# A change to a kernel

A Trainium2 kernel in Tile for eight cores. Each change is traced through the code before it is run; then its result is given, and at the end why.

## The inputs

From the reference program:

~~~python
kernel_name = 'mk_seq_postln_d1_jaxref_r4_b9217c'
_drawn_inputs = setup_float32
def setup_float32(seed: int=0):
    np.random.seed(seed)
    _w = jnp.asarray
    def _L0_attn_setup():
        import jax, jax.numpy as jnp
        import numpy as np
        B, S, D = (2, 512, 1024)
        NH, NKV = (32, 8)
        HD = D // NH
        NREP = NH // NKV
        SCALE = HD ** (-0.5)
        key = jax.random.key(0)
        kx, kq, kk, kv, ko = jax.random.split(key, 5)
        s = 0.02
        return {'x': jax.random.normal(kx, (B, S, D), dtype=jnp.float32), 'wq': jax.random.normal(kq, (D, NH * HD), dtype=jnp.float32) * s, 'wk': jax.random.normal(kk, (D, NKV * HD), dtype=jnp.float32) * s, 'wv': jax.random.normal(kv, (D, NKV * HD), dtype=jnp.float32) * s, 'wo': jax.random.normal(ko, (NH * HD, D), dtype=jnp.float32) * s}
    _L0_attn_in = _L0_attn_setup()
    def _L0_ffn_setup():
        import jax, jax.numpy as jnp
        import numpy as np
        B, S, IN, OUT = (4, 512, 1024, 1024)
        E, K, R = (8, 2, 16)
        CAP_FACTOR = 3.0
        ALPHA = 1.0 / R
        LN_EPS = 1e-05
        key = jax.random.key(0)
        ks = jax.random.split(key, 6)
        return {'x': jax.random.normal(ks[0], (B, S, IN), dtype=jnp.float32), 'weight': jax.random.normal(ks[1], (OUT, IN), dtype=jnp.float32) * 0.02, 'lora_A': jax.random.normal(ks[2], (E, IN, R), dtype=jnp.float32) / np.sqrt(R), 'lora_B': jax.random.normal(ks[3], (E, R, OUT), dtype=jnp.float32) * 0.02, 'gw1': jax.random.normal(ks[4], (4 * E, IN), dtype=jnp.float32) * 0.02, 'gb1': jnp.zeros((4 * E,), dtype=jnp.float32), 'ln_gamma': jnp.ones((4 * E,), dtype=jnp.float32), 'ln_beta': jnp.zeros((4 * E,), dtype=jnp.float32), 'gw2': jax.random.normal(ks[5], (E, 4 * E), dtype=jnp.float32) * 0.02, 'gb2': jnp.zeros((E,), dtype=jnp.float32)}
    _L0_ffn_in = _L0_ffn_setup()
    _d = {'L0_attn_x': _L0_attn_in['x'], 'L0_attn_wq': _L0_attn_in['wq'], 'L0_attn_wk': _L0_attn_in['wk'], 'L0_attn_wv': _L0_attn_in['wv'], 'L0_attn_wo': _L0_attn_in['wo'], 'L0_ffn_weight': _L0_ffn_in['weight'], 'L0_ffn_lora_A': _L0_ffn_in['lora_A'], 'L0_ffn_lora_B': _L0_ffn_in['lora_B'], 'L0_ffn_gw1': _L0_ffn_in['gw1'], 'L0_ffn_gb1': _L0_ffn_in['gb1'], 'L0_ffn_ln_gamma': _L0_ffn_in['ln_gamma'], 'L0_ffn_ln_beta': _L0_ffn_in['ln_beta'], 'L0_ffn_gw2': _L0_ffn_in['gw2'], 'L0_ffn_gb2': _L0_ffn_in['gb2']}
    _x0 = _d['L0_attn_x']
    _d['L0_attn_x'] = jax.random.normal(jax.random.fold_in(jax.random.key(0), 1), (2, 2048, 1024), dtype=_x0.dtype)
    del _x0
    return _d
def setup_float32(seed=0):
    import zlib
    import numpy as np
    out = dict(_drawn_inputs(seed))
    spreads = {'L0_ffn_gb1': (0.0, 0.8),
     'L0_ffn_ln_gamma': (1.0, 0.6),
     'L0_ffn_ln_beta': (0.0, 0.8),
     'L0_ffn_gb2': (0.0, 0.369)}
    factors = {'L0_attn_wq': 5.303,
     'L0_attn_wk': 5.276,
     'L0_ffn_lora_A': 3.626,
     'L0_ffn_lora_B': 3.624,
     'L0_ffn_gw1': 4.077,
     'L0_ffn_gw2': 4.125}
    for name, (base, spread) in spreads.items():
        noise = np.random.default_rng([zlib.crc32(name.encode()), seed]).standard_normal(out[name].shape)
        drawn = base * np.exp(spread * noise) if base else spread * noise
        out[name] = jnp.asarray(drawn.astype(out[name].dtype))
    for name, factor in factors.items():
        out[name] = (out[name] * factor).astype(out[name].dtype)
    return out
def setup_inputs():
    return {k: jnp.asarray(v).astype(jnp.bfloat16) for k, v in setup_float32(0).items()}
~~~

## The kernel

This version passes the check below.

~~~python
from contextlib import ExitStack
import ml_dtypes
import numpy as np
import concourse.bass as bass
import concourse.tile as tile
from concourse import mybir
from concourse.libnrt import (
    PhysicalAddress,
    get_dma_mask_from_physical,
    logical_to_physical_core_id,
)
BF = mybir.dt.bfloat16
F32 = mybir.dt.float32
HF = mybir.dt.float16
ALU = mybir.AluOpType
ACTF = mybir.ActivationFunctionType
SHIFT = 28.0
SCALE = 32.0 ** -0.5
CAP = 1536.0
EPS = 1e-5
NODE = 128
def input_shard_spec():
    return {"L0_attn_x": ("core_a", None, None)}
def phys_table(slot):
    return [logical_to_physical_core_id(lg, slot, trn_type="TRN2") for lg in range(NODE)]
def engines_for(ps, pd, n, taken):
    free = get_dma_mask_from_physical(ps, pd) & ~taken
    mine = [e for e in range(16) if free >> e & 1][:n]
    assert len(mine) == n
    return sum(1 << e for e in mine)
def kernel(tc, ins, outs):
    nc = tc.nc
    x = ins["L0_attn_x"]
    out = outs[0]
    tabs = [phys_table(0), phys_table(1)]
    n_arms = NODE if tabs[0] == tabs[1] else 4 * NODE
    ET = mybir.EngineType
    def arms():
        for arm in tc.SwitchCoreId([ET.Pool], n=n_arms):
            table = tabs[arm.node_id_4 & 1]
            me = arm.pa.phys
            lg = table.index(me)
            rank = lg % 8
            yield rank, me, [table[lg - rank + r] for r in range(8)]
    with ExitStack() as ctx:
        cp = ctx.enter_context(tc.sbuf_pool(name="consts", bufs=1))
        st = ctx.enter_context(tc.sbuf_pool(name="small", bufs=3))
        pid = nc.sync.partition_id()
        zr = ctx.enter_context(tc.sbuf_pool(name="zr", bufs=2))
        ptp = ctx.enter_context(tc.sbuf_pool(name="ptp", bufs=4))
        fin = ctx.enter_context(tc.sbuf_pool(name="fin", bufs=2))
        wT = cp.tile([128, 8, 1024], BF, name="wT")
        q1 = ctx.enter_context(tc.sbuf_pool(name="q1", bufs=1))
        scp = ctx.enter_context(tc.psum_pool(name="scp", bufs=3))
        op_ = ctx.enter_context(tc.psum_pool(name="op", bufs=1))
        mp = ctx.enter_context(tc.psum_pool(name="mp", bufs=1))
        coll_stack = ctx.enter_context(ExitStack())
        ident_np = np.zeros((128, 160), np.float32)
        ident_np[np.arange(128), np.arange(128)] = 1
        ident_np[np.arange(128), 128 + np.arange(128) % 32] = 1
        mask_np = np.zeros((4, 128, 128), np.float32)
        p = np.arange(128)
        for j in range(4):
            for qq in range(32):
                ok = (p % 32 < qq) | ((p % 32 == qq) & (p // 32 <= j))
                for r in range(4):
                    mask_np[j, 32 * r + qq] = np.where(ok, 0.0, -1e30)
        ident_d = nc.inline_tensor(ident_np.astype(ml_dtypes.bfloat16), name="ident_c")
        mask_d = nc.inline_tensor(mask_np.astype(ml_dtypes.bfloat16), name="mask_c")
        ident2 = cp.tile([128, 160], BF, name="ident2")
        ident, istk = ident2[:, 0:128], ident2[:, 128:160]
        mask = cp.tile([128, 128], BF, name="mask")
        identh = cp.tile([128, 128], HF, name="identh")
        ms = tc.manual_schedule(engines={ET.PE, ET.Activation, ET.DVE, ET.SP})
        ms.__enter__()
        xs = cp.tile([128, 4, 1024], BF, name="xs")
        xv = x[0].rearrange("(t i j) d -> i t j d", t=4, i=128, j=4)
        jr = pid % 4
        nc.scalar.dma_start(out=ident2[:], in_=ident_d[:])
        nc.vector.tensor_copy(identh[:], ident2[:, 0:128])
        for t in range(4):
            nc.sync.dma_start(out=xs[:, t], in_=xv[:, t, bass.ds(jr, 1), :].rearrange("i j d -> i (j d)"))
        wk = q1.tile([128, 8, 256], BF, name="wk", offset=0)
        wv = q1.tile([128, 8, 256], BF, name="wv", offset=4096)
        wq = q1.tile([128, 8, 1024], BF, name="wq", offset=8192)
        wo = cp.tile([128, 8, 1024], BF, name="wo")
        wn = q1.tile([128, 8, 1024], BF, name="wn", offset=49152)
        nc.scalar.dma_start(out=wk[:], in_=ins["L0_attn_wk"].rearrange("(k p) n -> p k n", p=128))
        nc.scalar.dma_start(out=wv[:], in_=ins["L0_attn_wv"].rearrange("(k p) n -> p k n", p=128))
        wqv = ins["L0_attn_wq"].rearrange("(k p) n -> p k n", p=128)
        nc.sync.dma_start(out=wq[:, :, 0:512], in_=wqv[:, :, 0:512])
        nc.sync.dma_start(out=mask[:], in_=mask_d[bass.ds(jr, 1)].rearrange("o p q -> (o p) q"))
        nc.sync.dma_start(out=wq[:, :, 512:1024], in_=wqv[:, :, 512:1024])
        wqp = q1.tile([128, 8, 8, 128], BF, name="wqp", offset=65536)
        ag = cp.tile([128, 8, 160], BF, name="ag")
        gw1n = cp.tile([32, 1024], BF, name="gw1n")
        lb = cp.tile([128, 1024], BF, name="lb")
        gv = cp.tile([1, 360], BF, name="gv")
        onesr = cp.tile([1, 128], BF, name="onesr")
        nc.gpsimd.memset(onesr[:], 1.0)
        ones32 = cp.tile([128, 32], BF, name="ones32")
        nc.gpsimd.memset(ones32[:], 1.0)
        onesf = cp.tile([1, 128], F32, name="onesf")
        nc.gpsimd.memset(onesf[:], 1.0)
        onesc = cp.tile([128, 1], F32, name="onesc")
        nc.gpsimd.memset(onesc[:], 1.0)
        mhalf = cp.tile([128, 1], F32, name="mhalf")
        nc.gpsimd.memset(mhalf[:], -0.5)
        iota8 = cp.tile([128, 8], F32, name="iota8")
        for e in range(8):
            nc.gpsimd.memset(iota8[:, e:e + 1], float(e))
        xT = q1.tile([128, 8, 512], BF, name="xT", offset=24576)
        kown = q1.tile([128, 2, 512], HF, name="kown", offset=40960)
        vown = q1.tile([128, 4, 256], HF, name="vown", offset=43008)
        KT = q1.tile([128, 4, 2, 512], HF, name="KT", offset=32768)
        V = cp.tile([128, 4, 4, 256], HF, name="V")
        qT = cp.tile([128, 8, 512], HF, name="qT")
        flip = [0]
        def evac(o, i):
            flip[0] ^= 1
            if flip[0]:
                return nc.vector.tensor_copy(o, i)
            return nc.scalar.copy(o, i)
        for t in range(4):
            ps = scp.tile([128, 2, 8, 128], BF, tag="s")
            for k in range(8):
                nc.tensor.transpose(ps[:, k // 4, k % 4], xs[:, t, 128 * k:128 * k + 128], ident)
            evac(xT[:, 0:4, 128 * t:128 * t + 128], ps[:, 0, 0:4])
            evac(xT[:, 4:8, 128 * t:128 * t + 128], ps[:, 1, 0:4])
        ps = scp.tile([128, 2, 512], F32, tag="s")
        for g in range(2):
            for k in range(8):
                nc.tensor.matmul(ps[:, g], lhsT=wk[:, k, 128 * g:128 * g + 128], rhs=xT[:, k], start=(k == 0), stop=(k == 7))
            evac(kown[:, g], ps[:, g])
        coll = tc.collective(replica_groups=[list(range(8))], shared_outs=[KT[:], V[:]], sems=3)
        cc = coll.__enter__()
        passed = cc.remote_sem_update_broadcast(cc.sems[2]).ins
        def quad_send(pairs, sem):
            for rank, me, phys in arms():
                b, jme = rank // 4, rank % 4
                taken, tr = 0, []
                for jd in range(4):
                    pd = phys[4 * b + jd]
                    eng = engines_for(me, pd, 4, taken)
                    taken |= eng
                    pa = PhysicalAddress.from_phys(pd)
                    lst = pairs(jme)
                    for n, (src, dst) in enumerate(lst):
                        es = [e for e in range(16) if eng >> e & 1]
                        per = 4 // len(lst)
                        m = sum(1 << e for e in es[per * n:per * n + per])
                        tr.append(bass.RemoteDMATransfer(
                            dma_engine_mask=m, srcs=[src],
                            dsts=[bass.Dst(dst, rid=pa.rid, pnc=pa.pnc, write_sem=sem.sem)],
                            alu_op=bass.HOSTGEN_ALU_COPY))
                cc.remote_dma_fused(tr)
        quad_send(lambda jme: [(kown[:], KT[:, jme])], cc.sems[0])
        for a2 in range(2):
            ps = scp.tile([128, 2, 512], F32, tag="s")
            for i in range(2):
                a = 2 * a2 + i
                for k in range(8):
                    nc.tensor.matmul(ps[:, i, 0:256], lhsT=xT[:, k, 128 * a:128 * a + 128], rhs=wv[:, k], start=(k == 0), stop=(k == 7))
                vlast = evac(vown[:, a], ps[:, i, 0:256])
        quad_send(lambda jme: [(vown[32 * s:32 * s + 32], V[32 * jme:32 * jme + 32, s]) for s in range(4)], cc.sems[1])
        cc.wait_inc(cc.sems[0], 16, acquire=[KT[:]])
        cc.wait_inc(cc.sems[1], 16, acquire=[V[:]])
        cc.wait_inc(cc.sems[2], passed.remote_sem_inc(), acquire=[V[:]])
        coll.__exit__(None, None, None)
        def late(d):
            tc.add_manual_dep(d.ins, vlast.ins.name, mybir.DependencyInfo(mybir.DependencyClass.Sync, mybir.DependencyReason.DATA), reason="after the projections' loads")
        wnv = ins["L0_ffn_weight"].rearrange("(k p) n -> p k n", p=128)
        wov = ins["L0_attn_wo"].rearrange("(g r u d) n -> g u r d n", g=2, r=4, u=4, d=32)
        first = nc.sync.dma_start(out=gw1n[:], in_=ins["L0_ffn_gw1"][:, :])
        late(first)
        nc.sync.dma_start(out=gv[:, 0:32], in_=ins["L0_ffn_gb1"][:].unsqueeze(0))
        nc.sync.dma_start(out=gv[:, 32:64], in_=ins["L0_ffn_ln_gamma"][:].unsqueeze(0))
        nc.sync.dma_start(out=gv[:, 64:96], in_=ins["L0_ffn_ln_beta"][:].unsqueeze(0))
        nc.sync.dma_start(out=gv[:, 96:104], in_=ins["L0_ffn_gb2"][:].unsqueeze(0))
        nc.sync.dma_start(out=gv[:, 104:360], in_=ins["L0_ffn_gw2"].rearrange("e f -> (e f)").unsqueeze(0))
        for e in range(8):
            nc.sync.dma_start(out=ag[:, :, 16 * e:16 * e + 16], in_=ins["L0_ffn_lora_A"][e].rearrange("(k p) r -> p k r", p=128))
        nc.sync.dma_start(out=wn[:, 0:4], in_=wnv[:, 0:4])
        nc.sync.dma_start(out=wn[:, 4:8], in_=wnv[:, 4:8])
        for g in range(2):
            for u in range(4):
                for r in range(4):
                    nc.sync.dma_start(out=wo[32 * r:32 * r + 32, g * 4 + u], in_=wov[g, u, r])
        nc.sync.dma_start(out=lb[:], in_=ins["L0_ffn_lora_B"].rearrange("e r o -> (e r) o"))
        KX = cp.tile([128, 2, 4, 4, 4, 32], HF, name="KX")
        def kx(g, a):
            nc.vector.tensor_copy(
                KX[:, g, a],
                KT[:, :, g, 128 * a:128 * a + 128].rearrange("p j (s c) -> p s j c", s=4))
        def permute(c):
            g, u = c // 4, c % 4
            nc.vector.tensor_copy(
                wqp[:, :, c].rearrange("p k (r d) -> p k r d", r=4),
                wq[:, :, 512 * g:512 * g + 512].rearrange("p k (r u d) -> p u k r d", r=4, u=4, d=32)[:, u])
        def q_chunk(c, pool=None):
            ps = (mp.tile([128, 512], F32, tag="m", name="qps"))
            for k in range(8):
                nc.tensor.matmul(ps[:], lhsT=wqp[:, k, c], rhs=xT[:, k], start=(k == 0), stop=(k == 7))
                if k in (1, 3, 5):
                    yield 450
            nc.vector.tensor_copy(qT[:, c], ps[:])
            yield 450
        for c in range(2):
            permute(c)
            ps = scp.tile([128, 2, 512], F32, tag="s")
            for k in range(8):
                nc.tensor.matmul(ps[:, 0], lhsT=wqp[:, k, c], rhs=xT[:, k], start=(k == 0), stop=(k == 7))
            evac(qT[:, c], ps[:, 0])
        for a in range(2):
            kx(0, a)
        attn = cp.tile([128, 3, 8, 128], HF, name="attn")
        z2 = q1.tile([128, 4, 1024], F32, name="z2", offset=65536)
        tmps = cp.tile([128, 4, 128], F32, name="tmps")
        oh = cp.tile([128, 4, 2, 8], F32, name="oh")
        G = cp.tile([128, 4, 2, 8], F32, name="G")
        gb = cp.tile([128, 360], F32, name="gb")
        OFF = {0: 0, 1: 128, 2: 224, 3: 288}
        def gate_setup():
            pst = mp.tile([128, 8, 32], BF, tag="m")
            for k in range(8):
                nc.tensor.transpose(pst[:, k], gw1n[:, 128 * k:128 * k + 128], ident2[0:32, 0:32])
            nc.vector.tensor_copy(ag[:, :, 128:160], pst[:])
            yield 500
            psg = mp.tile([128, 512], F32, tag="m")
            nc.tensor.matmul(psg[:, 0:360], lhsT=onesr[:], rhs=gv[:], start=True, stop=True)
            nc.vector.tensor_copy(gb[:], psg[:, 0:360])
            yield 200
        def wt_all():
            for k in range(8):
                ps = mp.tile([128, 8, 128], BF, tag="m")
                for o in range(8):
                    nc.tensor.transpose(ps[:, o], wn[:, o, 128 * k:128 * k + 128], ident)
                    if o == 3:
                        yield 250
                nc.vector.tensor_copy(wT[:, k].rearrange("p (o c) -> p o c", o=8), ps[:])
                yield 250
        def rstd_of(var, pool, tag):
            v = pool.tile([128, 1], F32, tag=tag + "v")
            nc.gpsimd.tensor_scalar(v[:], var, EPS, None, op0=ALU.add)
            r = pool.tile([128, 1], F32, tag=tag + "r")
            nc.gpsimd.tensor_tensor(r[:], v[:], mhalf[:], op=ALU.pow)
            return r
        def epilogue(t, slot):
            aT = attn[:, slot]
            z = zr.tile([128, 1024], F32, tag="z")
            stats = st.tile([128, 2, 6], F32, tag="stats")
            for h in range(2):
                sl = slice(512 * h, 512 * h + 512)
                ps = mp.tile([128, 512], F32, tag="m")
                nc.tensor.matmul(ps[:], lhsT=ident, rhs=xs[:, t, sl], start=True, stop=False)
                for c in range(8):
                    nc.tensor.matmul(ps[:], lhsT=aT[:, c], rhs=wo[:, c, sl], start=False, stop=(c == 7))
                    if c in (1, 3, 5):
                        yield 450
                nc.vector.bn_stats(stats[:, h], ps[:])
                nc.vector.tensor_copy(z[:, sl], ps[:])
                yield 450
            mv = st.tile([128, 2], F32, tag="mv")
            nc.vector.bn_aggr(mv[:], stats[:])
            r = rstd_of(mv[:, 1:2], st, "r1")
            y = zr.tile([128, 1024], HF, tag="y")
            yield 0
            nc.vector.tensor_scalar(y[:], z[:], mv[:, 0:1], r[:], op0=ALU.subtract, op1=ALU.mult)
            yield 0
            ps = mp.tile([128, 8, 128], HF, tag="m")
            for c in range(8):
                nc.tensor.transpose(ps[:, c], y[:, 128 * c:128 * c + 128], identh[:])
                if c == 3:
                    yield 250
            yT = zr.tile([128, 8, 128], HF, tag="yT")
            nc.vector.tensor_copy(yT[:], ps[:])
            yield 250
            ps = mp.tile([128, 512], F32, tag="m")
            for c in range(8):
                nc.tensor.matmul(ps[:, 0:160], lhsT=yT[:, c], rhs=ag[:, c], start=(c == 0), stop=(c == 7))
            nc.vector.tensor_copy(tmps[:, t], ps[:, 0:128])
            h1 = st.tile([128, 32], F32, tag="h1")
            nc.vector.tensor_add(h1[:], ps[:, 128:160], gb[:, 0:32])
            yield 600
            hs = st.tile([128, 6], F32, tag="hs")
            nc.vector.bn_stats(hs[:], h1[:])
            hm = st.tile([128, 2], F32, tag="hm")
            nc.vector.bn_aggr(hm[:], hs[:])
            hr = rstd_of(hm[:, 1:2], st, "r2")
            yield 0
            h2 = st.tile([128, 32], F32, tag="h2")
            nc.vector.tensor_scalar(h2[:], h1[:], hm[:, 0:1], hr[:], op0=ALU.subtract, op1=ALU.mult)
            nc.vector.tensor_mul(h2[:], h2[:], gb[:, 32:64])
            nc.vector.tensor_add(h2[:], h2[:], gb[:, 64:96])
            nc.vector.tensor_scalar(h2[:], h2[:], 0.0, None, op0=ALU.max)
            hw = st.tile([128, 8, 32], F32, tag="hw")
            nc.vector.tensor_mul(hw[:], h2[:].unsqueeze(1).to_broadcast([128, 8, 32]), gb[:, 104:360].rearrange("p (e f) -> p e f", e=8))
            ga = st.tile([128, 8], F32, tag="ga")
            nc.vector.reduce_sum(ga[:], hw[:], axis=mybir.AxisListType.X)
            nc.vector.tensor_add(ga[:], ga[:], gb[:, 96:104])
            mx = st.tile([128, 8], F32, tag="mx")
            mi = st.tile([128, 8], mybir.dt.uint32, tag="mi")
            nc.vector.max_with_indices(mx[:], mi[:], ga[:])
            mf = st.tile([128, 2], F32, tag="mf")
            nc.vector.tensor_copy(mf[:], mi[:, 0:2])
            yield 0
            for k in range(2):
                nc.vector.tensor_scalar(oh[:, t, k], iota8[:], mf[:, k:k + 1], None, op0=ALU.is_equal)
            dv = st.tile([128, 1], F32, tag="dv")
            nc.vector.tensor_sub(dv[:], mx[:, 1:2], mx[:, 0:1])
            ex = st.tile([128, 1], F32, tag="ex")
            nc.scalar.activation(ex[:], dv[:], ACTF.Exp)
            yield 0
            den = st.tile([128, 1], F32, tag="den")
            nc.vector.tensor_scalar(den[:], ex[:], 1.0, 16.0, op0=ALU.add, op1=ALU.mult)
            gg = st.tile([128, 2], F32, tag="gg")
            nc.vector.reciprocal(gg[:, 0:1], den[:])
            nc.vector.tensor_mul(gg[:, 1:2], gg[:, 0:1], ex[:])
            for k in range(2):
                nc.vector.tensor_scalar(G[:, t, k], oh[:, t, k], gg[:, k:k + 1], None, op0=ALU.mult)
            yield 0
            for h in range(2):
                sl = slice(512 * h, 512 * h + 512)
                ps = mp.tile([128, 512], F32, tag="m")
                nc.tensor.matmul(ps[:], lhsT=identh[:], rhs=y[:, sl], start=True, stop=False)
                for c in range(8):
                    nc.tensor.matmul(ps[:], lhsT=yT[:, c], rhs=wT[:, c, sl], start=False, stop=(c == 7))
                    if c in (1, 3, 5):
                        yield 450
                nc.vector.tensor_copy(z2[:, t, sl], ps[:])
                yield 450
        fill = []
        def pump(budget):
            while fill and budget > 0:
                try:
                    budget -= next(fill[0])
                    if budget > 0 and budget < 300:
                        break
                except StopIteration:
                    fill.pop(0)
        def scores(t, c, a):
            g, diag = c // 4, a == t
            A = scp.tile([128, 2, 512], F32, tag="s")
            B = scp.tile([128, 2, 512], F32, tag="s")
            SS = [A, A, B, B]
            off = OFF if diag else {s: 128 * s for s in range(4)}
            W = 320 if diag else 512
            for s in range(4):
                lo = 32 * s if diag else 0
                for r in range(4):
                    rows = slice(32 * r, 32 * r + 32)
                    nc.tensor.matmul(
                        SS[r][:, r % 2, off[s]:off[s] + 128 - lo],
                        lhsT=KX[rows, g, a, s].rearrange("p j c -> p (j c)"),
                        rhs=qT[rows, c, 128 * t + lo:128 * t + 128], start=(s == 0), stop=(s == 3 and not diag), skip_group_check=True)
            if diag:
                for s in range(4):
                    for r in range(4):
                        rows = slice(32 * r, 32 * r + 32)
                        nc.tensor.matmul(SS[r][:, r % 2, off[s]:off[s] + 32], lhsT=mask[rows], rhs=istk[rows],
                                         start=False, stop=(s == 3), skip_group_check=True)
            P = ptp.tile([128, 4, 512], BF, tag="P")
            nc.scalar.activation(P[:, 0:2, 0:W], A[:, :, 0:W], ACTF.Exp, bias=-SHIFT, scale=SCALE)
            nc.scalar.activation(P[:, 2:4, 0:W], B[:, :, 0:W], ACTF.Exp, bias=-SHIFT, scale=SCALE)
            return P
        otile = {}
        def values(t, c, a, P, slot):
            g, diag = c // 4, a == t
            off = OFF if diag else {s: 128 * s for s in range(4)}
            if a == 0:
                otile[t] = op_.tile([128, 2, 256], F32, tag="O", name="O")
            O = otile[t]
            for s in range(4):
                lo = 32 * s if diag else 0
                for r in range(4):
                    rows = slice(32 * r, 32 * r + 32)
                    kv = 32 * (4 * g + r)
                    nc.tensor.matmul(O[rows, 0, lo:128], lhsT=V[:, s, a, kv:kv + 32], rhs=P[:, r, off[s]:off[s] + 128 - lo],
                                     start=(a == 0 and s == 0), stop=False, skip_group_check=True)
                for r in range(4):
                    rows = slice(32 * r, 32 * r + 32)
                    nc.tensor.matmul(O[rows, 1, lo:128], lhsT=ones32[:], rhs=P[:, r, off[s]:off[s] + 128 - lo],
                                     start=False, stop=(diag and s == 3), skip_group_check=True)
            if diag:
                rc = st.tile([128, 128], F32, tag="rc")
                nc.vector.reciprocal(rc[:], O[:, 1, 0:128])
                nc.vector.tensor_mul(attn[:, slot, c], O[:, 0, 0:128], rc[:])
        def chain(*gens):
            for g_ in gens:
                yield from g_
        def kx_gen(g, a):
            kx(g, a)
            yield 0
        seq = []
        for c in range(8):
            seq.append((0, c, 0))
            seq += [(1, c, 0), (1, c, 1)]
        for t in (2, 3):
            for c in range(8):
                seq += [(t, c, a) for a in range(t + 1)]
        prev = None
        for n, (t, c, a) in enumerate(seq):
            P = scores(t, c, a)
            if prev is not None:
                values(*prev)
                if prev[0:3] == (1, 7, 1):
                    fill.append(epilogue(0, 0))
                    fill.append(epilogue(1, 1))
                if prev[0:3] == (2, 7, 2):
                    fill.append(epilogue(2, 2))
            if t == 0:
                for _ in chain(*[f for f in fill]):
                    pass
                fill.clear()
                if c + 2 < 8:
                    permute(c + 2)
                    fill.append(q_chunk(c + 2))
                if c == 2:
                    kx(1, 0)
                    kx(1, 1)
                if c == 4:
                    for g in range(2):
                        kx(g, 2)
                if c == 5:
                    for g in range(2):
                        kx(g, 3)
                if c == 6:
                    fill.append(gate_setup())
                if c == 7:
                    fill.append(wt_all())
            pump(900)
            prev = (t, c, a, P, t % 3)
        values(*prev)
        fill.append(epilogue(3, 0))
        while fill:
            pump(900)
        crow = cp.tile([1, 16], F32, name="crow")
        call = cp.tile([1, 8, 16], F32, name="call")
        ps = mp.tile([1, 512], F32, tag="m")
        nc.tensor.matmul(ps[:, 0:64], lhsT=onesc[:], rhs=oh[:].rearrange("p t k e -> p (t k e)"), start=True, stop=True)
        nc.vector.reduce_sum(crow[:], ps[:, 0:64].rearrange("p (t k) -> p k t", t=4), axis=mybir.AxisListType.X)
        with tc.collective(replica_groups=[list(range(8))], shared_outs=[call[:]], sems=1) as cc2:
            inc = cc2.remote_dma_broadcast_einops(call[:], crow[:], remote_sem=cc2.sems[0], repeat="R p f -> S p R f")
            cc2.wait_inc(cc2.sems[0], inc, acquire=[call[:]])
        ps = mp.tile([128, 512], F32, tag="m")
        nc.tensor.matmul(ps[:, 0:128], lhsT=onesf[:], rhs=call[:].rearrange("p r f -> p (r f)"), start=True, stop=True)
        cnt = st.tile([128, 16], F32, tag="cnt")
        nc.vector.reduce_sum(cnt[:], ps[:, 0:128].rearrange("p (r f) -> p f r", r=8), axis=mybir.AxisListType.X)
        al = st.tile([128, 16], F32, tag="al")
        nc.vector.tensor_scalar(al[:], cnt[:], CAP, None, op0=ALU.is_le)
        w2 = cp.tile([128, 4, 16], F32, name="w2")
        nc.vector.tensor_mul(w2[:], G[:].rearrange("p t k e -> p t (k e)"), al[:].unsqueeze(1).to_broadcast([128, 4, 16]))
        w = cp.tile([128, 4, 8], F32, name="w")
        nc.vector.tensor_add(w[:], w2[:, :, 0:8], w2[:, :, 8:16])
        ms.__exit__(None, None, None)
        R = [q1.tile([128, 8, 1024], BF, name=f"R{t}", offset=16384 * t) for t in range(4)]
        os_ = []
        for t in range(4):
            tw = fin.tile([128, 8, 16], BF, tag="tw")
            nc.vector.tensor_mul(tw[:], tmps[:, t].rearrange("p (e r) -> p e r", e=8), w[:, t].unsqueeze(2).to_broadcast([128, 8, 16]))
            ps = mp.tile([128, 1024], BF, tag="m")
            nc.tensor.transpose(ps[:, 0:128], tw[:].rearrange("p e r -> p (e r)"), ident)
            twT = fin.tile([128, 128], BF, tag="twT")
            nc.vector.tensor_copy(twT[:], ps[:, 0:128])
            stats = st.tile([128, 2, 6], F32, tag="stats")
            plt = scp.tile([128, 2, 512], F32, tag="s")
            for h in range(2):
                sl = slice(512 * h, 512 * h + 512)
                pl = plt[:, h]
                nc.tensor.matmul(pl, lhsT=twT[:], rhs=lb[:, sl], start=True, stop=True)
                nc.vector.tensor_add(z2[:, t, sl], pl, z2[:, t, sl])
                nc.vector.bn_stats(stats[:, h], z2[:, t, sl])
            mv = st.tile([128, 2], F32, tag="mv")
            nc.vector.bn_aggr(mv[:], stats[:])
            r = rstd_of(mv[:, 1:2], st, "r1")
            o = xs[:, t]
            nc.vector.tensor_scalar(o, z2[:, t], mv[:, 0:1], r[:], op0=ALU.subtract, op1=ALU.mult)
            os_.append(o)
        ov = out.rearrange("b (t i j) d -> b j t i d", t=4, i=128, j=4)
        with tc.collective(replica_groups=[list(range(8))], shared_outs=[r[:] for r in R], sems=4) as cc3:
            for t in range(4):
                for rank, me, phys in arms():
                    pa = PhysicalAddress.from_phys(phys[0])
                    m = get_dma_mask_from_physical(me, phys[0])
                    cc3.remote_dma_fused([bass.RemoteDMATransfer(
                        dma_engine_mask=m, srcs=[os_[t]],
                        dsts=[bass.Dst(R[t][:, rank], rid=pa.rid, pnc=pa.pnc, write_sem=cc3.sems[t].sem)],
                        alu_op=bass.HOSTGEN_ALU_COPY)])
            for rank, me, phys in arms():
                if rank == 0:
                    for t in range(4):
                        n = sum(bin(get_dma_mask_from_physical(p, phys[0])).count("1") for p in phys)
                        cc3.wait_inc(cc3.sems[t], n, acquire=[R[t][:]])
        p0 = nc.sync.partition_id()
        with tc.If(p0 == 0):
            for t in range(4):
                for r in range(8):
                    nc.sync.dma_start(out=ov[r // 4, r % 4, t], in_=R[t][:, r])
~~~

## The check

Each version is built for the chip and then run in the instruction-level simulator with its race detector on. The run must end, and the outputs must be finite and agree with the reference within bounds. A version can fail by a data race, a semaphore race, a deadlock, NaN or inf, wrong values, a read of memory that it has not written, or a refusal by the build. The simulator fills memory that was never written with NaN and refuses most reads of bytes that still belong to an earlier tile. Tile gives a tile its slot at its first write; tiles of one tag take their slots in the order in which the code first writes them, while other ready work may be reordered; a deadlock over slots is found when the kernel is built. The race detector takes semaphore waits and drains, with what follows from them, as order. Queue order serves between TensorE's matmuls and transposes, except in the row-tile case below; on another engine it does not order a compute instruction's write after an earlier compute instruction's read, whatever the distance. It also counts as data races, when nothing orders them, two engines on one PSUM bank and 32-partition quadrant, reads included; two matmuls from different row tiles of one tiling mode into one bank and quadrant; and two Pool instructions in which different Q7 cores both read or both write the same 16 partitions, the cores being counted from each operand's start partition. A wait on an engine's compute instruction covers its earlier compute instructions. Most reads of SBUF or PSUM bytes last written under another tensor's name are refused, padding included.

## Change 1, to the kernel above

~~~diff
--- before.py
+++ after.py
@@ -76,18 +76,22 @@
         xs = cp.tile([128, 4, 1024], BF, name="xs")
         xv = x[0].rearrange("(t i j) d -> i t j d", t=4, i=128, j=4)
         jr = pid % 4
-        nc.scalar.dma_start(out=ident2[:], in_=ident_d[:])
-        nc.vector.tensor_copy(identh[:], ident2[:, 0:128])
-        for t in range(4):
-            nc.sync.dma_start(out=xs[:, t], in_=xv[:, t, bass.ds(jr, 1), :].rearrange("i j d -> i (j d)"))
         wk = q1.tile([128, 8, 256], BF, name="wk", offset=0)
         wv = q1.tile([128, 8, 256], BF, name="wv", offset=4096)
         wq = q1.tile([128, 8, 1024], BF, name="wq", offset=8192)
         wo = cp.tile([128, 8, 1024], BF, name="wo")
         wn = q1.tile([128, 8, 1024], BF, name="wn", offset=49152)
-        nc.scalar.dma_start(out=wk[:], in_=ins["L0_attn_wk"].rearrange("(k p) n -> p k n", p=128))
-        nc.scalar.dma_start(out=wv[:], in_=ins["L0_attn_wv"].rearrange("(k p) n -> p k n", p=128))
+        nc.scalar.dma_start(out=ident2[:], in_=ident_d[:])
+        nc.vector.tensor_copy(identh[:], ident2[:, 0:128])
         wqv = ins["L0_attn_wq"].rearrange("(k p) n -> p k n", p=128)
+        def load_x(t):
+            nc.sync.dma_start(out=xs[:, t], in_=xv[:, t, bass.ds(jr, 1), :].rearrange("i j d -> i (j d)"))
+        load_x(0)
+        load_x(1)
+        nc.sync.dma_start(out=wv[:], in_=ins["L0_attn_wv"].rearrange("(k p) n -> p k n", p=128))
+        load_x(2)
+        load_x(3)
+        nc.sync.dma_start(out=wk[:], in_=ins["L0_attn_wk"].rearrange("(k p) n -> p k n", p=128))
         nc.sync.dma_start(out=wq[:, :, 0:512], in_=wqv[:, :, 0:512])
         nc.sync.dma_start(out=mask[:], in_=mask_d[bass.ds(jr, 1)].rearrange("o p q -> (o p) q"))
         nc.sync.dma_start(out=wq[:, :, 512:1024], in_=wqv[:, :, 512:1024])
@@ -110,9 +114,9 @@
         for e in range(8):
             nc.gpsimd.memset(iota8[:, e:e + 1], float(e))
         xT = q1.tile([128, 8, 512], BF, name="xT", offset=24576)
-        kown = q1.tile([128, 2, 512], HF, name="kown", offset=40960)
+        kown = [q1.tile([128, 512], HF, name=f"kown{g}", offset=40960 + 1024 * g) for g in range(2)]
         vown = q1.tile([128, 4, 256], HF, name="vown", offset=43008)
-        KT = q1.tile([128, 4, 2, 512], HF, name="KT", offset=32768)
+        KT = [q1.tile([128, 4, 512], HF, name=f"KT{g}", offset=32768 + 4096 * g) for g in range(2)]
         V = cp.tile([128, 4, 4, 256], HF, name="V")
         qT = cp.tile([128, 8, 512], HF, name="qT")
         flip = [0]
@@ -121,20 +125,9 @@
             if flip[0]:
                 return nc.vector.tensor_copy(o, i)
             return nc.scalar.copy(o, i)
-        for t in range(4):
-            ps = scp.tile([128, 2, 8, 128], BF, tag="s")
-            for k in range(8):
-                nc.tensor.transpose(ps[:, k // 4, k % 4], xs[:, t, 128 * k:128 * k + 128], ident)
-            evac(xT[:, 0:4, 128 * t:128 * t + 128], ps[:, 0, 0:4])
-            evac(xT[:, 4:8, 128 * t:128 * t + 128], ps[:, 1, 0:4])
-        ps = scp.tile([128, 2, 512], F32, tag="s")
-        for g in range(2):
-            for k in range(8):
-                nc.tensor.matmul(ps[:, g], lhsT=wk[:, k, 128 * g:128 * g + 128], rhs=xT[:, k], start=(k == 0), stop=(k == 7))
-            evac(kown[:, g], ps[:, g])
-        coll = tc.collective(replica_groups=[list(range(8))], shared_outs=[KT[:], V[:]], sems=3)
+        coll = tc.collective(replica_groups=[list(range(8))], shared_outs=[KT[0][:], KT[1][:], V[:]], sems=4)
         cc = coll.__enter__()
-        passed = cc.remote_sem_update_broadcast(cc.sems[2]).ins
+        passed = cc.remote_sem_update_broadcast(cc.sems[3]).ins
         def quad_send(pairs, sem):
             for rank, me, phys in arms():
                 b, jme = rank // 4, rank % 4
@@ -154,21 +147,38 @@
                             dsts=[bass.Dst(dst, rid=pa.rid, pnc=pa.pnc, write_sem=sem.sem)],
                             alu_op=bass.HOSTGEN_ALU_COPY))
                 cc.remote_dma_fused(tr)
-        quad_send(lambda jme: [(kown[:], KT[:, jme])], cc.sems[0])
-        for a2 in range(2):
+        def x_transpose(t):
+            ps = scp.tile([128, 2, 8, 128], BF, tag="s")
+            for k in range(8):
+                nc.tensor.transpose(ps[:, k // 4, k % 4], xs[:, t, 128 * k:128 * k + 128], ident)
+            evac(xT[:, 0:4, 128 * t:128 * t + 128], ps[:, 0, 0:4])
+            evac(xT[:, 4:8, 128 * t:128 * t + 128], ps[:, 1, 0:4])
+        def v_tiles(a0):
             ps = scp.tile([128, 2, 512], F32, tag="s")
             for i in range(2):
-                a = 2 * a2 + i
                 for k in range(8):
-                    nc.tensor.matmul(ps[:, i, 0:256], lhsT=xT[:, k, 128 * a:128 * a + 128], rhs=wv[:, k], start=(k == 0), stop=(k == 7))
-                vlast = evac(vown[:, a], ps[:, i, 0:256])
-        quad_send(lambda jme: [(vown[32 * s:32 * s + 32], V[32 * jme:32 * jme + 32, s]) for s in range(4)], cc.sems[1])
-        cc.wait_inc(cc.sems[0], 16, acquire=[KT[:]])
-        cc.wait_inc(cc.sems[1], 16, acquire=[V[:]])
-        cc.wait_inc(cc.sems[2], passed.remote_sem_inc(), acquire=[V[:]])
+                    nc.tensor.matmul(ps[:, i, 0:256], lhsT=xT[:, k, 128 * (a0 + i):128 * (a0 + i) + 128], rhs=wv[:, k], start=(k == 0), stop=(k == 7))
+                evac(vown[:, a0 + i], ps[:, i, 0:256])
+        x_transpose(0)
+        x_transpose(1)
+        v_tiles(0)
+        x_transpose(2)
+        x_transpose(3)
+        v_tiles(2)
+        quad_send(lambda jme: [(vown[32 * s:32 * s + 32], V[32 * jme:32 * jme + 32, s]) for s in range(4)], cc.sems[2])
+        ps = scp.tile([128, 2, 512], F32, tag="s")
+        for g in range(2):
+            for k in range(8):
+                nc.tensor.matmul(ps[:, g], lhsT=wk[:, k, 128 * g:128 * g + 128], rhs=xT[:, k], start=(k == 0), stop=(k == 7))
+            klast = nc.scalar.copy(kown[g][:], ps[:, g])
+            quad_send(lambda jme, g=g: [(kown[g][:], KT[g][:, jme])], cc.sems[g])
+        cc.wait_inc(cc.sems[3], passed.remote_sem_inc(), acquire=[V[:]])
+        cc.wait_inc(cc.sems[2], 16, acquire=[V[:]])
+        cc.wait_inc(cc.sems[0], 16, acquire=[KT[0][:]])
+        cc.wait_inc(cc.sems[1], 16, acquire=[KT[1][:]])
         coll.__exit__(None, None, None)
         def late(d):
-            tc.add_manual_dep(d.ins, vlast.ins.name, mybir.DependencyInfo(mybir.DependencyClass.Sync, mybir.DependencyReason.DATA), reason="after the projections' loads")
+            tc.add_manual_dep(d.ins, klast.ins.name, mybir.DependencyInfo(mybir.DependencyClass.Sync, mybir.DependencyReason.DATA), reason="after the projections' loads")
         wnv = ins["L0_ffn_weight"].rearrange("(k p) n -> p k n", p=128)
         wov = ins["L0_attn_wo"].rearrange("(g r u d) n -> g u r d n", g=2, r=4, u=4, d=32)
         first = nc.sync.dma_start(out=gw1n[:], in_=ins["L0_ffn_gw1"][:, :])
@@ -191,7 +201,7 @@
         def kx(g, a):
             nc.vector.tensor_copy(
                 KX[:, g, a],
-                KT[:, :, g, 128 * a:128 * a + 128].rearrange("p j (s c) -> p s j c", s=4))
+                KT[g][:, :, 128 * a:128 * a + 128].rearrange("p j (s c) -> p s j c", s=4))
         def permute(c):
             g, u = c // 4, c % 4
             nc.vector.tensor_copy(
@@ -201,16 +211,15 @@
             ps = (mp.tile([128, 512], F32, tag="m", name="qps"))
             for k in range(8):
                 nc.tensor.matmul(ps[:], lhsT=wqp[:, k, c], rhs=xT[:, k], start=(k == 0), stop=(k == 7))
-                if k in (1, 3, 5):
-                    yield 450
+                if k < 7:
+                    yield 263
             nc.vector.tensor_copy(qT[:, c], ps[:])
-            yield 450
-        for c in range(2):
-            permute(c)
-            ps = scp.tile([128, 2, 512], F32, tag="s")
-            for k in range(8):
-                nc.tensor.matmul(ps[:, 0], lhsT=wqp[:, k, c], rhs=xT[:, k], start=(k == 0), stop=(k == 7))
-            evac(qT[:, c], ps[:, 0])
+            yield 263
+        permute(0)
+        ps = scp.tile([128, 2, 512], F32, tag="s")
+        for k in range(8):
+            nc.tensor.matmul(ps[:, 0], lhsT=wqp[:, k, 0], rhs=xT[:, k], start=(k == 0), stop=(k == 7))
+        nc.scalar.copy(qT[:, 0], ps[:, 0])
         for a in range(2):
             kx(0, a)
         attn = cp.tile([128, 3, 8, 128], HF, name="attn")
@@ -236,9 +245,9 @@
                 for o in range(8):
                     nc.tensor.transpose(ps[:, o], wn[:, o, 128 * k:128 * k + 128], ident)
                     if o == 3:
-                        yield 250
+                        yield 270
                 nc.vector.tensor_copy(wT[:, k].rearrange("p (o c) -> p o c", o=8), ps[:])
-                yield 250
+                yield 270
         def rstd_of(var, pool, tag):
             v = pool.tile([128, 1], F32, tag=tag + "v")
             nc.gpsimd.tensor_scalar(v[:], var, EPS, None, op0=ALU.add)
@@ -252,42 +261,41 @@
             for h in range(2):
                 sl = slice(512 * h, 512 * h + 512)
                 ps = mp.tile([128, 512], F32, tag="m")
-                nc.tensor.matmul(ps[:], lhsT=ident, rhs=xs[:, t, sl], start=True, stop=False)
                 for c in range(8):
-                    nc.tensor.matmul(ps[:], lhsT=aT[:, c], rhs=wo[:, c, sl], start=False, stop=(c == 7))
-                    if c in (1, 3, 5):
-                        yield 450
-                nc.vector.bn_stats(stats[:, h], ps[:])
-                nc.vector.tensor_copy(z[:, sl], ps[:])
-                yield 450
+                    nc.tensor.matmul(ps[:], lhsT=aT[:, c], rhs=wo[:, c, sl], start=(c == 0), stop=(c == 7))
+                    if c < 7:
+                        yield 263
+                nc.vector.tensor_add(z[:, sl], ps[:], xs[:, t, sl])
+                nc.vector.bn_stats(stats[:, h], z[:, sl])
+                yield 263
             mv = st.tile([128, 2], F32, tag="mv")
             nc.vector.bn_aggr(mv[:], stats[:])
             r = rstd_of(mv[:, 1:2], st, "r1")
             y = zr.tile([128, 1024], HF, tag="y")
-            yield 0
+            yield None
             nc.vector.tensor_scalar(y[:], z[:], mv[:, 0:1], r[:], op0=ALU.subtract, op1=ALU.mult)
-            yield 0
+            yield None
             ps = mp.tile([128, 8, 128], HF, tag="m")
             for c in range(8):
                 nc.tensor.transpose(ps[:, c], y[:, 128 * c:128 * c + 128], identh[:])
                 if c == 3:
-                    yield 250
+                    yield 270
             yT = zr.tile([128, 8, 128], HF, tag="yT")
             nc.vector.tensor_copy(yT[:], ps[:])
-            yield 250
+            yield 270
             ps = mp.tile([128, 512], F32, tag="m")
             for c in range(8):
                 nc.tensor.matmul(ps[:, 0:160], lhsT=yT[:, c], rhs=ag[:, c], start=(c == 0), stop=(c == 7))
             nc.vector.tensor_copy(tmps[:, t], ps[:, 0:128])
             h1 = st.tile([128, 32], F32, tag="h1")
             nc.vector.tensor_add(h1[:], ps[:, 128:160], gb[:, 0:32])
-            yield 600
+            yield 800
             hs = st.tile([128, 6], F32, tag="hs")
             nc.vector.bn_stats(hs[:], h1[:])
             hm = st.tile([128, 2], F32, tag="hm")
             nc.vector.bn_aggr(hm[:], hs[:])
             hr = rstd_of(hm[:, 1:2], st, "r2")
-            yield 0
+            yield None
             h2 = st.tile([128, 32], F32, tag="h2")
             nc.vector.tensor_scalar(h2[:], h1[:], hm[:, 0:1], hr[:], op0=ALU.subtract, op1=ALU.mult)
             nc.vector.tensor_mul(h2[:], h2[:], gb[:, 32:64])
@@ -303,14 +311,14 @@
             nc.vector.max_with_indices(mx[:], mi[:], ga[:])
             mf = st.tile([128, 2], F32, tag="mf")
             nc.vector.tensor_copy(mf[:], mi[:, 0:2])
-            yield 0
+            yield None
             for k in range(2):
                 nc.vector.tensor_scalar(oh[:, t, k], iota8[:], mf[:, k:k + 1], None, op0=ALU.is_equal)
             dv = st.tile([128, 1], F32, tag="dv")
             nc.vector.tensor_sub(dv[:], mx[:, 1:2], mx[:, 0:1])
             ex = st.tile([128, 1], F32, tag="ex")
             nc.scalar.activation(ex[:], dv[:], ACTF.Exp)
-            yield 0
+            yield None
             den = st.tile([128, 1], F32, tag="den")
             nc.vector.tensor_scalar(den[:], ex[:], 1.0, 16.0, op0=ALU.add, op1=ALU.mult)
             gg = st.tile([128, 2], F32, tag="gg")
@@ -318,24 +326,24 @@
             nc.vector.tensor_mul(gg[:, 1:2], gg[:, 0:1], ex[:])
             for k in range(2):
                 nc.vector.tensor_scalar(G[:, t, k], oh[:, t, k], gg[:, k:k + 1], None, op0=ALU.mult)
-            yield 0
+            yield None
             for h in range(2):
                 sl = slice(512 * h, 512 * h + 512)
                 ps = mp.tile([128, 512], F32, tag="m")
-                nc.tensor.matmul(ps[:], lhsT=identh[:], rhs=y[:, sl], start=True, stop=False)
                 for c in range(8):
-                    nc.tensor.matmul(ps[:], lhsT=yT[:, c], rhs=wT[:, c, sl], start=False, stop=(c == 7))
-                    if c in (1, 3, 5):
-                        yield 450
-                nc.vector.tensor_copy(z2[:, t, sl], ps[:])
-                yield 450
+                    nc.tensor.matmul(ps[:], lhsT=yT[:, c], rhs=wT[:, c, sl], start=(c == 0), stop=(c == 7))
+                    if c < 7:
+                        yield 263
+                nc.vector.tensor_add(z2[:, t, sl], ps[:], y[:, sl])
+                yield 263
         fill = []
         def pump(budget):
-            while fill and budget > 0:
+            while fill and budget >= 260:
                 try:
-                    budget -= next(fill[0])
-                    if budget > 0 and budget < 300:
-                        break
+                    cost = next(fill[0])
+                    if cost is None:
+                        return
+                    budget -= cost
                 except StopIteration:
                     fill.pop(0)
         def scores(t, c, a):
@@ -382,58 +390,56 @@
                     nc.tensor.matmul(O[rows, 1, lo:128], lhsT=ones32[:], rhs=P[:, r, off[s]:off[s] + 128 - lo],
                                      start=False, stop=(diag and s == 3), skip_group_check=True)
             if diag:
-                rc = st.tile([128, 128], F32, tag="rc")
-                nc.vector.reciprocal(rc[:], O[:, 1, 0:128])
-                nc.vector.tensor_mul(attn[:, slot, c], O[:, 0, 0:128], rc[:])
+                rs = st.tile([128, 2, 128], F32, tag="rs")
+                nc.vector.tensor_copy(rs[:], O[:, :, 0:128])
+                nc.gpsimd.tensor_tensor(attn[:, slot, c], rs[:, 0], rs[:, 1], op=ALU.divide)
         def chain(*gens):
             for g_ in gens:
                 yield from g_
         def kx_gen(g, a):
             kx(g, a)
-            yield 0
+            yield None
         seq = []
         for c in range(8):
-            seq.append((0, c, 0))
-            seq += [(1, c, 0), (1, c, 1)]
+            seq += [(0, c, 0), (1, c, 0), (1, c, 1)]
         for t in (2, 3):
             for c in range(8):
                 seq += [(t, c, a) for a in range(t + 1)]
-        prev = None
-        for n, (t, c, a) in enumerate(seq):
-            P = scores(t, c, a)
-            if prev is not None:
-                values(*prev)
-                if prev[0:3] == (1, 7, 1):
-                    fill.append(epilogue(0, 0))
-                    fill.append(epilogue(1, 1))
-                if prev[0:3] == (2, 7, 2):
-                    fill.append(epilogue(2, 2))
-            if t == 0:
-                for _ in chain(*[f for f in fill]):
+        lag = []
+        def step():
+            prev = lag.pop(0)
+            values(*prev)
+            if prev[0:3] == (1, 7, 1):
+                fill.extend([epilogue(0, 0), epilogue(1, 1)])
+            if prev[0:3] == (2, 7, 2):
+                fill.append(epilogue(2, 2))
+        for t, c, a in seq:
+            if t == 0 and c > 0:
+                for _ in chain(*fill):
                     pass
                 fill.clear()
-                if c + 2 < 8:
-                    permute(c + 2)
-                    fill.append(q_chunk(c + 2))
+            P = scores(t, c, a)
+            lag.append((t, c, a, P, t % 3))
+            if len(lag) > 2:
+                step()
+            if t == 0:
+                if c + 1 < 8:
+                    permute(c + 1)
+                    fill.append(q_chunk(c + 1))
                 if c == 2:
                     kx(1, 0)
                     kx(1, 1)
-                if c == 4:
+                if c in (4, 5):
                     for g in range(2):
-                        kx(g, 2)
-                if c == 5:
-                    for g in range(2):
-                        kx(g, 3)
-                if c == 6:
-                    fill.append(gate_setup())
+                        kx(g, c - 2)
                 if c == 7:
-                    fill.append(wt_all())
-            pump(900)
-            prev = (t, c, a, P, t % 3)
-        values(*prev)
+                    fill.extend([gate_setup(), wt_all()])
+            pump(750 if a < t else 350)
+        while lag:
+            step()
         fill.append(epilogue(3, 0))
         while fill:
-            pump(900)
+            pump(1000)
         crow = cp.tile([1, 16], F32, name="crow")
         call = cp.tile([1, 8, 16], F32, name="call")
         ps = mp.tile([1, 512], F32, tag="m")
~~~

### Trace

1. The diff, hunk by hunk.
- Loads: `wv` and `wk` move to the SP queue, between the four `xs` loads; `ident2` stays on ACT.
- `kown` and `KT` split by g: 1024 B tiles from offset 40960, 4096 B tiles from 32768.
- The collective opens before the transposes, with `sems=4`; V is sent first (sem 2), then K per g (sems 0, 1); `passed` uses sem 3.
- `late` hangs on `klast`; `kx` reads `KT[g]`.
- Only chunk 0 of q is made before the loop; yields are finer.
- Residual adds move from PE to DVE (`z`, `z2`).
- `pump` stops below 260 or on None.
- `values` copies O to `rs` (tag in `st`), and Pool divides into `attn`.
- The loop lags two steps through `lag`.

2. Loads. `wk`, `wv`, `wq` are declared before their DMAs, and `load_x` fills all `xs[:, t]` before the transposes read them. `identh` is copied after the `ident2` DMA. Each reader follows its writer in code, so Tile places the waits.

3. Offsets. KT0 is 32768 to 36864 and KT1 36864 to 40960, since 4·512·2 = 4096 B. kown0 is 40960 to 41984, kown1 to 43008, where `vown` begins and runs to 45056. `xT` ends at 32768 and `wn` begins at 49152. Nothing overlaps among live tiles. `R` later covers them as it covered the joint tiles, after their last reads in code.

4. Semaphore counts. For K the list has one pair, so `per` = 4 and each destination takes 4 engines from each of 4 sources: 16. For V there are four pairs, `per` = 1, 4 increments per source: 16. The waits are `cc.wait_inc(cc.sems[0], 16, ...)`, likewise sems 1 and 2, and sem 3 has only `passed`. Can one wait be met by another send's increments? Each send has its own semaphore, so no; the Trainium skill on DMA asks for just this separation and for the full count.

5. Collective opened earlier. Peers may now write KT and V sooner. Does any earlier tile own these bytes? q1's 32768 to 40960 has no earlier user and V is its own tile. The sends wait for `vown` and `kown[g]`, whose producers (PE, ACT, DVE) need nothing received. The `passed` wait comes first but depends on the cores' broadcasts, which come in code before any `wait_inc`. No cycle.

6. PSUM in the projections. `x_transpose` puts k 0 to 3 in bank 0 and k 4 to 7 at byte 2048, bank 1; the evacuations take one bank each. K: `ps[:, 0]` is copied by ACT while PE writes `ps[:, 1]`, another bank. V tiles use bank i. No engine pair shares a bank without Tile's dependency.

7. q chunks. At (0,0,0) `permute(1)` is emitted and `q_chunk(1)` is queued; at (0,1,0) the drain, `if t == 0 and c > 0`, runs before `scores`. So `qT[:, 1]` is written before its read. At c = 4, chunk 4 was queued at c = 3 and drained. At c = 6 chunk 7 is queued and drained at the start of c = 7. `z2` shares 65536 with `wqp`, and its first write comes in an epilogue, after that last read. Closed.

8. KX. Before the loop (0,0), (0,1); at c = 2 (1,0), (1,1), needed from c = 4; blocks 2 and 3 at c = 4 and 5, needed at t = 2 and t = 3. All are written before use.

9. Slots with lag 2. `P` lives for n, n−1 and n−2 when `step()` runs: 3 of 4 slots. scp: A and B take two of three, freed by the exps, which precede later waits on ACT. O has one slot; `values` runs in `seq` order and each diagonal step copies O out before the next first write. No slot cycle.

10. Does `attn` slot 0 get overwritten by t = 3 before `epilogue(0, 0)` has been emitted? Value n is emitted at step n+2, so (1,7,1) is emitted at (2,0,1) and (3,0,3) at (3,1,1). Pumps: 350 takes one unit, 750 takes two (750−270−270 = 210). Gate setup uses (0,7,0) and the start of (1,7,0). `wt_all` units done: 2, 3 by (1,7,1), 8 after (2,0,2), 13 after (2,1,2), 15 after (2,2,0), 16 at (2,2,1), which also takes epilogue 0's first unit. Then 2, 7, 12, 14, and 16 at (2,5,1). All of its `aT` reads are emitted by then, well before (3,1,1). Epilogues 1 and 2 have slots 1 and 2 to themselves. `wT`, `ag` and `gb` precede by the FIFO.

11. `mp` has one slot. Generators run one at a time from `fill[0]`, so no two hold "m". After the loop `while fill` empties it before the `crow` matmul. None makes `pump` return, yet the generator advanced, so the loop ends.

12. Pool divide. `nc.gpsimd.tensor_tensor(attn[:, slot, c], rs[:, 0], rs[:, 1], op=ALU.divide)` reads SBUF only, so the skill's ban on Pool access to PSUM is met through the DVE copy. O columns 0:128 in both halves are written for s = 0, lo = 0. Every operand starts at partition 0, so the Q7 cores keep their own partitions. PE reads `attn` after it with a tracked wait; `rs` has three slots with a release from Pool. The kernel already uses `pow` there.

13. Residuals. `tensor_add(z, ps, xs)` and `tensor_add(z2, ps, y)` take one PSUM input each. The first matmul now has `start=(c == 0)`, so accumulation starts clean. `xs` is overwritten only by the final `o`.

14. Space. consts 85720, q1 81920, zr 16384, ptp 16384, fin 1024 make 201432. `st` with 32 B rounding: 2976·3 = 8928. Total 210360 against 224 − 16, about 208 KiB (Trainium skill on SBUF). About 2.5 KiB is left, of which constants' rounding takes under 100 B. It fits.

15. Weighing. No suspicion followed through to a failure. The riskiest new access is the Pool write of `attn` slot 0 at t = 3, closed by the pump count of step 10 and the tracked wait; next is space, closed in bytes. The forecast is a pass, with some doubt left for the earlier collective entry.

Verdict before the run: it passes the check (chance of passing: 80 in 100).

### Result

The version was refused by the build.

~~~text
AssertionError: tensor_tensor on nc.gpsimd: divide with in0 dt.float32, in1 dt.float32 and out dt.float16 has no Pool-engine datapath: with a floating-point out the Pool engine runs only pow, or add, subtract and mult on floating-point inputs (neuron-cc: NCC_IBIR766 "the Pool engine only supports pow/add/subtract/mult for float TensorTensor", or NCC_IXCG966 / NCC_IXCG083 when in0 is a 32- or 64-bit integer); use nc.vector.tensor_tensor
~~~

## Trying a fix

The message refuses a `tensor_tensor` on `nc.gpsimd` with `divide`, in0 and in1 float32 and out float16. Only one line fits: `nc.gpsimd.tensor_tensor(attn[:, slot, c], rs[:, 0], rs[:, 1], op=ALU.divide)`, where `rs` is F32 and `attn` is HF. Change 1 brought it in. For a floating-point out Pool runs only pow, add, subtract and mult, so the `pow` in `rstd_of`, which step 12 leaned on, says nothing for `divide`. No other printed Pool `tensor_tensor` divides. A repair that keeps the final operation on Pool has to supply the quotient with an allowed Pool operation. DVE already reads both halves of O, so it can copy the numerator and store the reciprocal of the sums in `rs`; Pool then multiplies. A DVE reciprocal and `tensor_mul`, as before the change, would also do, but would take the final operation away from Pool.

~~~diff
--- before.py
+++ after.py
@@ -392,6 +392,7 @@
             if diag:
                 rs = st.tile([128, 2, 128], F32, tag="rs")
-                nc.vector.tensor_copy(rs[:], O[:, :, 0:128])
-                nc.gpsimd.tensor_tensor(attn[:, slot, c], rs[:, 0], rs[:, 1], op=ALU.divide)
+                nc.vector.tensor_copy(rs[:, 0], O[:, 0, 0:128])
+                nc.vector.reciprocal(rs[:, 1], O[:, 1, 0:128])
+                nc.gpsimd.tensor_tensor(attn[:, slot, c], rs[:, 0], rs[:, 1], op=ALU.mult)
         def chain(*gens):
             for g_ in gens:
~~~

The message itself lists mult on floating-point inputs as allowed, and both inputs are float32 in SBUF. The reciprocal of the sums is the one the passing kernel took. `rs` keeps its size and three slots, so the space total stands. Both DVE reads of O precede its next first write, and Pool waits for both writes of `rs`. The patch adds little risk; what remains is a race or refusal that the build error hid, most likely around the earlier collective. Chance of passing: 80 in 100.

The patched version passed the check.

The run confirms that the build takes the multiply on Pool and that the version passes the whole check; the patched version was not run on a chip. The patch cures the fault for the check and adds no wait as a line of its own. It gives up part of the change: the reciprocal is back on VectorE, as a second read of O, and only the multiply stays on Pool.

## Why change 1 failed

The rule that decides the case comes from the message: for a floating-point output, Pool's `tensor_tensor` has a short list of operations, and divide is not on it. The builder asserts on the instruction itself; no schedule, slot count or input value plays a part. Before the change these lines were safe because VectorE did both parts, with `nc.vector.reciprocal(rc[:], O[:, 1, 0:128])` and a `tensor_mul`.

On a chip. The build refuses this version, so no program exists and nothing reaches a chip.

The trace in hindsight. Step 12 went wrong. It checked memory, partitions, waits and slots, but took the operation as legal: "The kernel already uses `pow` there." That shows only that pow is accepted. The starting kernel's Pool arithmetic is `op=ALU.add` in a `tensor_scalar` and `op=ALU.pow` in a `tensor_tensor`, so divide was new for that engine and needed a check of its own.

Step 10's pump count holds. The 500 unit of `gate_setup` is spent at (0, 7, 0); at (1, 7, 0) the pump spends 200 on its rest and then 270 twice, so two `wt_all` units are done there, and at (1, 7, 1) the budget of 350 makes it three. Step 1 has a small slip without effect on the result: only `wv` is loaded between the `xs` loads, while `wk` comes after `load_x(3)`.

To carry over. When a change moves arithmetic to Pool, check the operation itself for that engine and those dtypes, besides memory and partitions: the message allows a `tensor_tensor` with a floating-point output only pow, or add, subtract and mult on floating-point inputs. Another operation already used there proves nothing for the new one.
